# A change to a kernel

A Trainium2 kernel in raw Bass. Each change is traced through the code before it is run; then its result is given, and at the end why.

## The inputs

The reference program's inputs, by name, type and shape:

~~~text
x: float32 [12500, 64]
src: int32 [200000]
dst: int32 [200000]
edge_attr_64: float32 [200000, 64]
edge_weight1: float32 [200000, 1]
L0_gnn_We1: float32 [64, 64]
L0_gnn_be1: float32 [64]
L0_gnn_We2: float32 [64, 64]
L0_gnn_be2: float32 [64]
L0_gnn_Wn1: float32 [128, 128]
L0_gnn_bn1: float32 [128]
L0_gnn_Wn2: float32 [128, 64]
L0_gnn_bn2: float32 [64]
L0_gnn_Ws1: float32 [64, 64]
L0_gnn_bs1: float32 [64]
L0_gnn_Ws2: float32 [64, 64]
L0_gnn_bs2: float32 [64]
~~~

## The kernel

This version passes the check below. Parts that the changes do not touch are left out, as marked.

~~~python
from contextlib import ExitStack
import numpy as np
import concourse.bass as bass
from concourse import mybir
from concourse.alu_op_type import AluOpType as ALU
F32 = mybir.dt.float32
BF16 = mybir.dt.bfloat16
I32 = mybir.dt.int32
U8 = mybir.dt.uint8
ACT = mybir.ActivationFunctionType
AX_X = mybir.AxisListType.X
LN2 = float(np.log(2.0))
P = 128
PAIR = 2 * P
QUAD = 2 * PAIR
HALF = 64
W = 46
RING = 4
ARING = 16
EPS = 1e-5
SHARES = 2
SOON = 2
BRING = 8
ROWS0 = 32
ROWS_EVERY = 16
ROWS_N = 23
ROWS_BEFORE = 22
ROWS_TURN = (16,) * 8
ROWS_FIRST = tuple(sum(ROWS_TURN[:n]) for n in range(len(ROWS_TURN)))
IN_RANGE = "windows' places are the least of N - W and of destinations, which are nodes"
IN_X = "sources are nodes"
def reached(i, n):
    return not isinstance(i, int) or i >= n
def steps(eng, first, last, peel, unroll, body, tail=0):
    start = first + peel
    assert start % unroll == 0
    stop = start + max(0, (last - tail - start) // unroll * unroll)
    for i in range(first, min(start, last)):
        body(i, i % unroll)
    if stop > start:
        with eng.Fori(start, stop - unroll + 1, unroll) as base:
            for u in range(unroll):
                body(base + u, u)
    for i in range(stop, last):
        body(i, i % unroll)
def per_ring(i, u, ring, count):
    if isinstance(i, int):
        return count * (i // ring + 1)
    return (i - u + ring) * (count // ring)
def gnn_layer(nc, x, src, dst, edge_attr, dist, We1, be1, We2, be2, Wn1, bn1, Wn2, bn2,
              Ws1, bs1, Ws2, bs2, out):
    N, D = x.shape
    E = src.shape[0]
    F = 2 * D
    assert D == 64 and F == P and N > P
    PB = 125
    GN = 4 * PB
    NG = N // GN
    NB = 4 * NG
    assert NG * GN == N
    X_GROUPS = [0, 2, 8, 14, 20, NG]
    NS = len(X_GROUPS) - 1
    SB = -(-N // P)
    SB += SB % 2
    NQ = -(-E // QUAD)
    FULL = E // QUAD
    REM = E - FULL * QUAD
    REMP = REM - PAIR
    assert FULL == NQ - 1 and REMP > 0 and PAIR % REMP == 0 and REMP % 64 == 0
    NT = 4 * NQ
    RG = -(-NQ // P)
    RL = NQ - (RG - 1) * P
    assert RG > 1 and RL > 1
    ROW_QUADS = [ROWS0 + ROWS_EVERY * i for i in range(ROWS_N)]
    assert sum(ROWS_TURN) == P and all(n % 4 == 0 for n in ROWS_TURN) and 2 * len(ROWS_TURN) == ROWS_EVERY
    assert ROWS0 % 2 == 0 and ROWS0 >= ROWS_EVERY and ROW_QUADS[-1] < NQ - 4
    STEPS = 8
    NODE0 = 206
    BACK = 4
    EARLY = NG - 3
    TAIL0 = NODE0 + STEPS * EARLY
    assert NODE0 % 2 == 0 and EARLY % 2 == 0 and TAIL0 + STEPS < NQ < TAIL0 + STEPS + 3
    SHARE0 = 4
    SHARE1 = SHARE0 + 4 * (NG - SHARES)
    LATE = 16
    assert SHARES == 2 and SHARE0 % 4 == 0 and SHARE1 % ARING == 0 and SHARE1 < NODE0
    def group_at(s):
        return EARLY + (s - TAIL0) // STEPS, (s - TAIL0) % STEPS
    def rows_of(g):
        return P if g < RG - 1 else RL
    with ExitStack() as ctx:
        ctx.enter_context(nc.allow_non_contiguous_dma(reason="small tables"))
        def sb(name, shape, dt=F32):
            return ctx.enter_context(nc.sbuf_tensor(name, shape, dt))
        def sem(name):
            return ctx.enter_context(nc.semaphore(name))
        rel_tab = nc.dram_tensor("rel_tab", (2, RG * P, PAIR), U8, kind="Internal").ap()
        b_tab = nc.dram_tensor("b_tab", (N, F), F32, kind="Internal").ap()
        w_tab = nc.dram_tensor("w_tab", (1, RG * P * 2), I32, kind="Internal").ap()
        wb_tab = nc.dram_tensor("wb_tab", (1, RG * P * 2), I32, kind="Internal").ap()
# ... lines 101 to 119 left out
        epsb = sb("epsb", [P, 1])
        be1c = sb("be1c", [P, 1])
        bn1c = sb("bn1c", [P, 1])
        bs1c = sb("bs1c", [P, 1])
        neg_b = sb("neg_b", [P, 2])
# ... lines 125 to 160 left out
        lg = sb("lg", [P, 2, QUAD + PAIR])
# ... lines 162 to 167 left out
        dst_i = rows_d[:, :, :].rearrange("p g e -> p (g e)")[:, 0:NT].bitcast(I32)
        row_at = rows_i[0:1, :, :, :].rearrange("p a g e -> p (a g e)")[:, 0:ROWS_N * P]
        gen_flat = sb("gen_flat", [P, 10 * P])
        gen_oh = gen_flat[:, 0:8 * P].rearrange("p (k t w) -> p k t w", k=2, w=P)
# ... lines 172 to 178 left out
        ps = ctx.enter_context(nc.psum_tensor("ps", [P, 8, 512], F32))
        ps_xe, ps_s = ps[:, 4, :], ps[:, 7, :]
        ps_hg = [ps[:, 6, :], ps[:, 5, :]]
        ps_t = [ps[:, 4, 0:2 * PB], ps[:, 5, 0:2 * PB]]
        ps_sh = [ps[0:PB, 0:2, 0:2 * F], ps[0:PB, 2:4, 0:2 * F]]
# ... lines 184 to 190 left out
        ps_s_end = ps[:, 4, :]
        ld_src = [sem(f"ld_src{k}") for k in range(2)]
        ld_x = [sem(f"ld_x{k}") for k in range(NS)]
        ld_soon = sem("ld_soon")
        ld_dst, ld_dist, ld_wn, ld_w, ld_bd, ld_b = (sem(n) for n in (
            "ld_dst", "ld_dist", "ld_wn", "ld_w", "ld_bd", "ld_b"))
        zeroed, rows_filled, consts, iotas, iota_f, dve_chain = (sem(n) for n in (
            "zeroed", "rows_filled", "consts", "iotas", "iota_f", "dve_chain"))
        src_rows, rel_rows, row_t, row_e = (sem(n) for n in ("src_rows", "rel_rows", "row_t", "row_e"))
        rel_ready, rel_stored, rel_begun, w_ready, w_stored, w_loaded = (sem(n) for n in (
            "rel_ready", "rel_stored", "rel_begun", "w_ready", "w_stored", "w_loaded"))
        span_ready, span_t, flag_ready = sem("span_ready"), sem("span_t"), sem("flag_ready")
        acc_zeroed, shifted, bias_mm, bias_ready = (sem(n) for n in ("acc_zeroed", "shifted", "bias_mm", "bias_ready"))
        t_mm, t_e, sh_mm, sh_act, sh_dve = (sem(n) for n in ("t_mm", "t_e", "sh_mm", "sh_act", "sh_dve"))
        sh_st = [sem(f"sh_st{k}") for k in range(SHARES)]
        xg_b, lt_mm, lt_e, ls_mm, ls_b = (sem(n) for n in ("xg_b", "lt_mm", "lt_e", "ls_mm", "ls_b"))
        s_ea = {k: sem(f"s_ea{k}") for k in range(0, RING, 2)}
        s_ga = [sem(f"s_ga{k}") for k in range(ARING)]
        s_bw = {k: sem(f"s_bw{k}") for k in range(0, BRING, 2)}
        s_rel = {k: sem(f"s_rel{k}") for k in range(0, RING, 2)}
        xe_t, xe_e, oht_b, oh_b, z_mm, n_abs, e_abs, n_exp, e_exp, z_ln, hid_b, hg_mm, gc_b, msg_b, sc_mm, flushed = (
            sem(n) for n in ("xe_t", "xe_e", "oht_b", "oh_b", "z_mm", "n_abs", "e_abs", "n_exp", "e_exp", "z_ln", "hid_b",
                             "hg_mm", "gc_b", "msg_b", "sc_mm", "flushed"))
        g_wbc, g_dst, g_idx, g_begun, g_a, g_rel, g_src = (sem(n) for n in (
            "g_wbc", "g_dst", "g_idx", "g_begun", "g_a", "g_rel", "g_src"))
        g_oh, g_mm, g_add = ([sem(f"{n}{k}") for k in range(2)] for n in ("g_oh", "g_mm", "g_add"))
        ld_row, row_ready, wb_ready, wb_stored = (sem(n) for n in ("ld_row", "row_ready", "wb_ready", "wb_stored"))
        handed = sem("handed")
        s_stage = [sem(f"s_stage{k}") for k in range(2)]
        filled, hg_set = sem("filled"), sem("hg_set")
        x_sum, x_two, xc_ready = sem("x_sum"), sem("x_two"), sem("xc_ready")
        h_mm, h_abs, h_relu, h_exp, h_ln, h_b, y_mm, y_add, y_sq, y_sum, y_out, s_out = (sem(n) for n in (
            "h_mm", "h_abs", "h_relu", "h_exp", "h_ln", "h_b", "y_mm", "y_add", "y_sq", "y_sum", "y_out", "s_out"))
        v_eps, v_ln, r_exp, r_sq, r_cor, r_ready = (sem(n) for n in ("v_eps", "v_ln", "r_exp", "r_sq", "r_cor", "r_ready"))
        block = ctx.enter_context(nc.Block())
        def row(v):
            return v.rearrange("(a f) -> a f", a=1)
        def col(v):
            return v.rearrange("(f a) -> f a", a=1)
        def general_of(eng):
            eng.wait_ge(flag_ready, 1)
            return eng.value_load(flag_i[0:1, 0:1], min_val=0, max_val=1)
        def issue_ea(eng, q, u):
            if isinstance(q, int) and q == NQ - 1:
                full = edge_attr[q * QUAD:q * QUAD + PAIR, :].rearrange("(p j) d -> p (j d)", j=2)
                eng.dma_start(ea[:, u, 0, :], full).then_inc(s_ea[u], 16)
                part = edge_attr[q * QUAD + PAIR:E, :].rearrange("(p j) d -> p (j d)", j=2)
                eng.dma_start(ea[0:REMP // 2, u, 1, :], part).then_inc(s_ea[u], 16)
            else:
                two = edge_attr[bass.ds(q * QUAD, 2 * QUAD), :]
                eng.dma_start(ea[:, u:u + 2, :, :].rearrange("p q k c -> p (q k) c"),
                              two.rearrange("(m p j) d -> p m (j d)", p=P, j=2)).then_inc(s_ea[u], 16)
        N_DST = 4
        XCOLS = 3 * RG
        @block.sync
        def _(sp):
            def load_tail(t, to, done):
                sp.dma_start(to[0:RL - 1, RG - 1, :],
                             t[(RG - 1) * P * QUAD:FULL * QUAD].rearrange("(r e) -> r e", e=QUAD)).then_inc(done, 16)
                sp.dma_start(to[RL - 1:RL, RG - 1, 0:PAIR],
                             t[FULL * QUAD:FULL * QUAD + PAIR].rearrange("(r e) -> r e", r=1)).then_inc(done, 16)
                sp.dma_start(to[RL - 1:RL, RG - 1, PAIR:QUAD].rearrange("r (k e) -> r k e", e=REMP),
                             t[FULL * QUAD + PAIR:E].rearrange("(r e) -> r e", r=1).unsqueeze(1).broadcast_to(
                                 [1, PAIR // REMP, REMP])).then_inc(done, 16)
            def head(t, g0, g1):
                return t[g0 * P * QUAD:g1 * P * QUAD].rearrange("(g p e) -> p g e", p=P, e=QUAD)
            ed = dist.rearrange("e a -> (e a)")
            sp.dma_start(srcT[:, 0:4 * SOON].rearrange("p (m j) -> p m j", j=2),
                         src[0:SOON * QUAD].rearrange("(m p j) -> p m j", p=P, j=2)).then_inc(ld_soon, 16)
            sp.dma_start(rows_i[:, 0, 0:1, :], head(src, 0, 1)).then_inc(ld_src[0], 16)
            sp.dma_start(rows_i[:, 1, 0:RG - 1, :], head(dst, 0, RG - 1)).then_inc(ld_dst, 16)
            sp.wait_ge(rows_filled, 1)
            load_tail(dst, rows_i[:, 1], ld_dst)
            def load_ea(q, u):
                if reached(q, RING):
                    sp.wait_ge(xe_t, q - (RING - 2))
                issue_ea(sp, q, u)
            def load_rel(q, u):
                if reached(q, RING):
                    sp.wait_ge(oht_b, q - (RING - 2))
                    sp.sem_inc(rel_begun, 1)
                sp.dma_start(relb[:, u:u + 2, :].rearrange("p q e -> p (q e)"),
                             rel_tab[:, bass.ds(q, 2), :].rearrange("k q e -> k (q e)").unsqueeze(1).broadcast_to(
                                 [2, HALF, 2 * PAIR])).then_inc(s_rel[u], 16)
            def load_bw(q, v, firsts):
                if reached(q, BRING):
                    sp.wait_ge(z_mm, q - (BRING - 2))
                for n, first in enumerate(firsts):
                    sp.dma_start(bw[n % 2 * HALF:n % 2 * HALF + W, v + n // 2, :].bitcast(U8),
                                 b_bytes[bass.ds(first, W * F * 4)].rearrange("(r b) -> r b", b=F * 4)).then_inc(s_bw[v], 16)
            def load_rows(q):
                i, turn = divmod(q - (ROWS0 - ROWS_BEFORE), ROWS_EVERY)
                turn //= 2
                if not (q >= ROWS0 - ROWS_BEFORE and i < ROWS_N):
                    return
                if i == 0 and turn == 0:
                    sp.wait_ge(row_ready, 1)
                if i >= 2 and turn == 0:
                    sp.wait_ge(xe_t, ROW_QUADS[i - 2] + 1)
                first, n = ROWS_FIRST[turn], ROWS_TURN[turn]
                _, places = nc.values_load_multi_w_load_instructions(
                    row_at[:, i * P + first:i * P + first + n], engines=(mybir.EngineType.SP,), min_val=0,
                    max_val=(N - 1) * D * 4, skip_runtime_bounds_check_because=IN_X)
                for r, place in enumerate(places):
                    sp.dma_start(stage[first + r:first + r + 1, i % 2, :].bitcast(U8),
                                 x_bytes[bass.ds(place, D * 4)].rearrange("(r b) -> r b", r=1)).then_inc(s_stage[i % 2], 16)
            def hand_rows(q):
                i = (q - (ROWS0 - 4)) // ROWS_EVERY
                if (q - (ROWS0 - 4)) % ROWS_EVERY or not 0 <= i < ROWS_N:
                    return
                quad = ROW_QUADS[i]
                sp.wait_ge(s_stage[i % 2], P * 16 * (i // 2 + 1))
                sp.wait_ge(xe_t, quad - (ARING - 1))
                sp.dma_start(ga[:, quad % ARING, 1, 1, :], stage[:, i % 2, :]).then_inc(handed, 16)
            def load_x(n):
                some = slice(X_GROUPS[n], X_GROUPS[n + 1])
                sp.dma_start(xs[0:PB, :, :].rearrange("p (g b) d -> p g (b d)", b=4)[:, some, :],
                             x.rearrange("(g p b) d -> p g (b d)", p=PB, b=4)[:, some, :]).then_inc(ld_x[n], 16)
# ... lines 309 to 315 left out
            def store_share(g, slot):
                if isinstance(g, int) and g < SHARES:
                    sp.wait_ge(sh_act, g + 1)
                    sp.wait_ge(sh_dve, g + 1)
                else:
                    sp.wait_ge(ls_b, (g - SHARES) * 4 + 4)
                sp.dma_start(b_tab[bass.ds(g * GN, GN), :].rearrange("(p b) f -> p (b f)", b=4),
                             share[0:PB, slot, :, :].rearrange("p b f -> p (b f)")).then_inc(sh_st[slot], 16)
            def share_stored(half, slot):
                sp.wait_ge(sh_st[slot], half * 16 + 16)
# ... lines 326 to 331 left out
            def fast_step(q, v):
                if v % 2:
                    return
                u = v % RING
                n = 1 if isinstance(q, int) and q == NQ - 1 else 2
                _, firsts = nc.values_load_multi_w_load_instructions(
                    wb_all[0:1, bass.ds(q * 2, 2 * n)], engines=(mybir.EngineType.SP,), min_val=0, max_val=(N - W) * F * 4,
                    skip_runtime_bounds_check_because=IN_RANGE)
                load_rel(q, u)
                load_bw(q, v, firsts)
                load_rows(q)
                hand_rows(q)
            def general_step(q, u):
                if reached(q, 1):
                    sp.wait_ge(g_a, q * 128)
                sp.wait_ge(g_dst, 3)
                sp.wait_ge(ld_soon, 16)
                sp.dma_start(gen_idx[:, 0:4], srcT[:, bass.ds(q * 4, 4)]).then_inc(g_idx, 16)
                sp.dma_start(gen_idx[:, 4:8], dst_i[:, bass.ds(q * 4, 4)]).then_inc(g_idx, 16)
                if u % 2 == 0 and reached(q, RING):
                    load_ea(q, u)
            def store(g):
                sp.wait_ge(y_out, g + 1)
                rows = out[bass.ds(g * GN, GN), :].rearrange("(p b) d -> p (b d)", b=4)
                sp.dma_start(rows, xs[0:PB, bass.ds(g * 4, 4), :].rearrange("p b d -> p (b d)")).then_inc(s_out, 16)
            general = general_of(sp)
            with sp.If(general):
                sp.wait_ge(g_src, 1)
                sp.dma_start(w_bc, w_tab[:, 0:NQ * 2].broadcast_to([P, NQ * 2])).then_inc(g_wbc, 16)
                for n in range(1, NS):
                    load_x(n)
                steps(sp, 0, NQ, RING, RING, general_step, tail=1)
                with sp.Fori(0, EARLY) as g:
                    store(g)
            with sp.Else():
                sp.wait_ge(row_e, XCOLS)
                sp.dma_start(row_at.rearrange("p (i e) -> p i e", e=P),
                             src[(ROWS0 + 1 - ROWS_EVERY) * QUAD:(ROW_QUADS[-1] + 1) * QUAD].rearrange(
                                 "(a i e) -> a i e", a=1, e=ROWS_EVERY * QUAD)[:, :, (ROWS_EVERY - 1) * QUAD + PAIR + 1:ROWS_EVERY * QUAD:2]).then_inc(ld_row, 16)
                for q in range(BRING):
                    fast_step(q, q)
                for n in range(1, NS):
                    load_x(n)
                ahead = NODE0 + STEPS
                for q in range(BRING, NQ):
                    stored, made, node = (q - 12) // 4, (q - 7) // 4, (q - (ahead + STEPS - 1)) // STEPS
                    if q % 4 == 0 and 1 <= stored < NG:
                        share_stored(stored // 2, stored % 2)
                    fast_step(q, q % BRING)
                    if q % 4 == 3 and SHARES <= made < NG:
                        store_share(made, made % 2)
# ... lines 383 to 388 left out
        def _(pool):
            pool.memset(ident[:, :], 0.0).then_inc(consts, 1)
            pool.wait_ge(consts, 1)
            pool.affine_select(out=ident[:, :], in_=ident[:, :], compare_op=ALU.not_equal, fill=1.0,
                               base=0, pattern=[[-1, P]], channel_multiplier=1).then_inc(consts, 1)
            pool.iota(iota_i[:, :], pattern=[[1, P]], base=0, channel_multiplier=0).then_inc(iotas, 1)
            pool.iota(iota_pi[:, :], pattern=[[1, 1]], base=0, channel_multiplier=1).then_inc(iotas, 1)
            def gather(to, idx, t, done, inc=16):
                pool.indirect_dma_start(to[:, t % 2, t // 2, :], None, x,
                                        bass.IndirectOffsetOnAxis(ap=idx[:, t:t + 1], axis=0)).then_inc(done, inc)
            def gather_rows(to, idx, done):
                for t in range(4):
                    gather(to, idx, t, done)
            def fast_step(q):
                if q == 0:
                    pool.wait_ge(ld_soon, 16)
                if q == SOON:
                    pool.wait_ge(row_e, 1)
                if q >= P and q % P == 0:
                    pool.wait_ge(row_e, 2 * RG + q // P + 1)
                if q >= ARING:
                    pool.wait_ge(xe_t, q - (ARING - 1))
                to, idx, done = ga[:, q % ARING], srcT[:, 4 * q:4 * q + 4], s_ga[q % ARING]
                if q in ROW_QUADS:
                    gather(to, idx, 0, done)
                    gather(to, idx, 1, done)
                    pool.wait_ge(handed, 16 * (ROW_QUADS.index(q) + 1))
                    gather(to, idx, 2, done, 32)
                else:
                    gather_rows(to, idx, done)
            def general_step(q, u):
                pool.wait_ge(g_idx, q * 32 + 32)
                if reached(q, 1):
                    pool.wait_ge(xe_t, q)
                pool.sem_inc(g_begun, 1)
                gather_rows(ga[:, 0], gen_idx[:, 0:4], g_a)
                gather_rows(ga[:, 1], gen_idx[:, 4:8], g_a)
            for q in range(ARING):
                fast_step(q)
            general = general_of(pool)
            with pool.If(general):
                for q in range(ARING):
                    pool.wait_ge(s_ga[q], 64)
                pool.wait_ge(g_src, 1)
                steps(pool, 0, NQ, RING, RING, general_step, tail=1)
            with pool.Else():
                for q in range(ARING, NQ):
                    fast_step(q)
        @block.tensor
        def _(pe):
            pe.wait_ge(consts, 2)
            def transpose_rows(k, g, n):
                rows = rows_of(g)
                if n >= 2:
                    pe.wait_ge(row_e, n - 1)
                for t in range(4):
                    first = (t // 2) * PAIR + t % 2
                    mm = pe.transpose(ps[:, 6 + n % 2, t * P:t * P + rows],
                                      rows_f[k][0:rows, g, first:first + PAIR - 1:2], ident[0:rows, 0:rows])
                mm.then_inc(row_t, 1)
            def turn(g):
                pe.wait_ge(ld_x[0], 16)
                for h in range(2):
                    mm = pe.transpose(ps_t[g % 2][:, h * PB:(h + 1) * PB],
                                      xs[0:PB, 4 * g + 2 * h:4 * g + 2 * h + 2, :].rearrange("p c d -> p (c d)"),
                                      ident[0:PB, 0:PB])
                mm.then_inc(t_mm, 1)
            def shares(g):
                pe.wait_ge(t_e, g + 1)
                for h in range(2):
                    for c in range(2):
                        half = slice(c * D, (c + 1) * D)
                        mm = pe.matmul(ps_sh[g % 2][:, c, h * F:(h + 1) * F], xT[half, g % 2, h, :], wn1[half, 1, :],
                                       start=True, stop=True)
                mm.then_inc(sh_mm, 1)
# ... lines 464 to 486 left out
            pe.wait_ge(shifted, 1)
            pe.matmul(ps[:, 7, 0:D], shift[:, 0, :], wn2[:, :], start=True, stop=True)
            pe.matmul(ps[:, 7, D:2 * D], shift[0:D, 1, :], we2s[:, :], start=True, stop=True)
            pe.matmul(ps[:, 7, 2 * D:3 * D], shift[0:D, 2, :], ws2[0:D, :], start=True, stop=True).then_inc(bias_mm, 1)
            pe.wait_ge(bias_ready, 1)
            pe.wait_ge(ld_bd, 16 * 4)
            for hg in ps_hg:
                mm = pe.matmul(hg, ident[:, :], bsum[:, :, :, :].rearrange("p h k d -> p (h k d)"), start=True, stop=True)
            mm.then_inc(hg_set, 1)
            pe.wait_ge(sh_act, SHARES)
            pe.wait_ge(sh_dve, SHARES)
            def transposes(q, v):
                u = v % RING
                pe.wait_ge(s_ea[u - u % 2], per_ring(q, u, RING, 16) + (16 if isinstance(q, int) and q == NQ - 1 else 0))
                pe.wait_ge(s_ga[v], per_ring(q, v, ARING, 64))
                if reached(q, 1):
                    pe.wait_ge(xe_e, q)
                for k in range(2):
                    pe.transpose(ps_xe[:, k * P:(k + 1) * P], ea[:, u, k, :], ident[:, :])
                for j in range(2):
                    mm = pe.transpose(ps_xe[:, PAIR + j * P:PAIR + (j + 1) * P],
                                      ga[:, v, j, :, :].rearrange("p k d -> p (k d)"), ident[:, :])
                mm.then_inc(xe_t, 1)
            def gates_in(u, slot):
                for j in range(2):
                    half = slice(j * D, (j + 1) * D)
                    for k in range(2):
                        mm = pe.matmul(ps[k * D:(k + 1) * D, 2 * (u % 2) + j, PAIR:PAIR + P], we1[half, :],
                                       xe[half, slot, 0, k * P:(k + 1) * P], start=True, stop=True)
                return mm
            def share_turn(s):
                pe.wait_ge(xg_b, s)
                for h in range(2):
                    mm = pe.transpose(ps_lt[:, h, :], xg[0:PB, 2 * h:2 * h + 2, :].rearrange("p c d -> p (c d)"),
                                      ident[0:PB, 0:PB])
                mm.then_inc(lt_mm, 4)
            def share_half(s, h):
                pe.wait_ge(lt_e, s - (2 * h + 1))
                for c in range(2):
                    half = slice(c * D, (c + 1) * D)
                    mm = pe.matmul(ps_lsh[:, c, :], xT[half, 0, h, :], wn1[half, 1, :], start=True, stop=True,
                                   skip_group_check=True)
                mm.then_inc(ls_mm, 2)
            def share_step(s, off):
                if off == 0:
                    share_turn(s)
                if off % 2 == 1:
                    share_half(s, off // 2)
            def front(q, v, node=None, share_off=None):
                u, b = v % RING, v % BRING
                pe.wait_ge(xe_e, q + 1)
                if reached(q, 2):
                    pe.wait_ge(hid_b, q - 1)
                pe.wait_ge(oht_b, q + 1)
                pe.wait_ge(s_bw[b - b % 2], per_ring(q, b, BRING, 64) - (32 if isinstance(q, int) and q == NQ - 1 else 0))
                for end in range(2):
                    for k in range(2):
# ... lines 544 to 550 left out
                if share_off is not None:
                    share_step(q, share_off)
                gates_in(u, u).then_inc(z_mm, 1)
            def mid(q, u, hg):
                pe.wait_ge(hid_b, q + 1)
                pe.wait_ge(filled, q + 1)
                for t in range(4):
                    pe.matmul(hg[:, t * D:(t + 1) * D], hid[:, u % 2, t * P:(t + 1) * P], wn2[:, :],
                              start=False, stop=False, skip_group_check=True)
                gates = hg[:, PAIR:2 * PAIR].rearrange("p (k j d) -> p k j d", k=2, j=2)
                for j in range(2):
                    mm = pe.matmul(gates[:, :, j, :], hid[:, u % 2, QUAD + j * P:QUAD + (j + 1) * P],
                                   we2[:, :].rearrange("p (k d) -> p k d", k=2),
                                   start=False, stop=(j == 1), skip_group_check=True)
                mm.then_inc(hg_mm, 1)
            def back(q, u, sums=ps_s):
                pe.wait_ge(oh_b, q + 1 if isinstance(q, int) and q == NQ - 1 else q + 2)
                pe.wait_ge(msg_b, q + 1)
                if reached(q, 1) and sums is ps_s:
                    pe.wait_ge(flushed, q)
                for j in range(2):
                    for k in range(2):
                        mm = pe.matmul(sums[k * D:(k + 1) * D, 0:W], msg[:, u % 2, 2 * k + j, :],
                                       oh[:, u, 2 * k + j, :], start=(j == 0), stop=(j == 1))
                mm.then_inc(sc_mm, 1)
            def node_hidden(g, hidden_units=ps_h):
                sums = acc[:, bass.ds(g * GN, GN)].rearrange("f (p b) -> f b p", b=4)
                for h in range(2):
                    for c in range(2):
                        mm = pe.matmul(hidden_units[:, c, :], ws1d[:, h, :, :].rearrange("f i d -> f (i d)"), sums[:, 2 * h + c, :],
                                       start=(h == 0), stop=(h == 1), skip_group_check=True)
                mm.then_inc(h_mm, 1)
            def node_out(g, y=ps_y):
                pe.wait_ge(h_b, g + 1)
                if reached(g, 1):
                    pe.wait_ge(y_add, g)
                for c in range(2):
                    mm = pe.matmul(y[:, c, :], hidn[:, c * PB:(c + 1) * PB],
                                   ws2d[:, :, :].rearrange("f h d -> f (h d)"), start=True, stop=True)
                mm.then_inc(y_mm, 1)
            def node_step(s, g, off):
                if off == 0:
                    pe.wait_ge(flushed, s - BACK)
                    node_hidden(g)
                if off == 3:
                    node_out(g)
# ... lines 597 to 610 left out
            def general_step(q, u):
                pe.wait_ge(s_ea[u - u % 2], per_ring(q, u, RING, 16) + (16 if isinstance(q, int) and q == NQ - 1 else 0))
                pe.wait_ge(g_a, q * 128 + 128)
                if reached(q, 1):
                    pe.wait_ge(xe_e, q)
                for k in range(2):
                    pe.transpose(ps_xe[:, k * P:(k + 1) * P], ea[:, u, k, :], ident[:, :])
                for end in range(2):
                    for j in range(2):
                        mm = pe.transpose(ps[:, 4 + end, PAIR + j * P:PAIR + (j + 1) * P],
                                          ga[:, end, j, :, :].rearrange("p k d -> p (k d)"), ident[:, :])
                mm.then_inc(xe_t, 1)
                pe.wait_ge(xe_e, q + 1)
                if reached(q, 2):
                    pe.wait_ge(hid_b, q - 1)
                for end in range(2):
                    for k in range(2):
                        half = slice(k * D, (k + 1) * D)
                        pe.matmul(ps[:, 2 * (u % 2) + k, 0:PAIR], wn1[half, end, :], xe[half, end, 1, :],
                                  start=(end == 0), stop=(end == 1), skip_group_check=True)
                gates_in(u, 0).then_inc(z_mm, 1)
                mid(q, u, ps_hg[0])
                with pe.Fori(0, SB // 2) as b:
                    for k in range(2):
                        pe.wait_ge(msg_b, q + 1)
                        pe.wait_ge(g_oh[k], q * (SB // 2) + b + 1)
                        pe.wait_ge(g_add[1 - k], q * (SB // 2) + b + 1)
# ... lines 638 to 642 left out
            with pe.If(general):
                steps(pe, 0, NQ, RING, RING, general_step, tail=1)
                pe.wait_ge(flushed, NQ)
                with pe.Fori(0, NG) as g:
                    node_hidden(g)
                    node_out(g)
            with pe.Else():
# ... lines 650 to 666 left out
                back(NQ - 3, (NQ - 3) % RING)
                pe.wait_ge(flushed, NQ - 1 - BACK)
                node_hidden(NG - 2, ps_h_end)
                mid(NQ - 1, (NQ - 1) % RING, ps_hg[(NQ - 1) % 2])
                back(NQ - 2, (NQ - 2) % RING)
                node_out(NG - 2, ps_y_end)
                back(NQ - 1, (NQ - 1) % RING, ps_s_end)
                pe.wait_ge(flushed, NQ)
                pe.wait_ge(h_relu, NG - 1)
                node_hidden(NG - 1, ps_h_end)
                node_out(NG - 1, ps_y_end)
        @block.scalar
        def _(act):
            act.preload_act_table_set("sigmoid_and_others")
            def evacuate_rows(to, g, n):
                act.wait_ge(row_t, n + 1)
                rows = rows_of(g)
                tv = to[:, 4 * P * g:4 * (P * g + rows)].rearrange("p (r t) -> p t r", t=4)
                pv = ps[:, 6 + n % 2, :].rearrange("p (t r) -> p t r", t=4)[:, :, 0:rows]
                return tv, pv
# ... lines 687 to 697 left out
            act.dma_start(we2s[:, :], We2).then_inc(ld_w, 16)
            act.dma_start(bn1c[:, :], col(bn1)).then_inc(ld_w, 16)
            for h in range(2):
                half = slice(h * D, (h + 1) * D)
                act.dma_start(be1c[half, :], col(be1)).then_inc(ld_w, 16)
                act.dma_start(bs1c[half, :], col(bs1)).then_inc(ld_w, 16)
                act.dma_start(ws1[half, :], Ws1).then_inc(ld_w, 16)
# ... lines 705 to 712 left out
            for h in range(2):
                ins = act.activation(iota_p[h * HALF:(h + 1) * HALF, :], iota_pi[h * HALF:(h + 1) * HALF, :], ACT.Copy,
                                     bias=float(-HALF * h))
            ins.then_inc(iota_f, 1)
            act.wait_ge(w_ready, 1)
# ... lines 718 to 738 left out
            for r in range(RG):
                tv, pv = evacuate_rows(cutT, r, RG + 1 + r)
                act.activation(tv, pv, ACT.Sigmoid, bias=cutb[:, 0:1], scale=-5.0).then_inc(row_e, 1)
            act.preload_act_table_set("natural_log_exp_and_others")
            for r in range(1, RG):
                tv, pv = evacuate_rows(srcT, r, 2 * RG + r)
                act.copy(tv, pv).then_inc(row_e, 1)
            act.wait_ge(ld_w, 16 * 10)
            act.wait_ge(hg_set, 1)
            def evacuate(q, u):
                act.wait_ge(xe_t, q + 1)
                if reached(q, RING):
                    act.wait_ge(z_mm, q - (RING - 1))
                act.copy(xe[:, u, :, :].rearrange("p h e -> p (h e)"), ps_xe[:, :]).then_inc(xe_e, 1)
            def sizes(q, u):
                act.wait_ge(z_mm, q + 1)
                if reached(q, 2):
                    act.wait_ge(hid_b, q - 1)
                z = ps[:, 2 * (u % 2):2 * (u % 2) + 2, :]
                act.activation(lg[:, u % 2, 0:QUAD].rearrange("p (k e) -> p k e", k=2), z[:, :, 0:PAIR],
                               ACT.Abs, bias=bn1c[:, 0:1]).then_inc(n_abs, 1)
                act.activation(lg[:, u % 2, QUAD:QUAD + PAIR].rearrange("p (j e) -> p j e", j=2), z[:, :, PAIR:PAIR + P],
                               ACT.Abs, bias=be1c[:, 0:1]).then_inc(e_abs, 1)
            def logs(q, u):
                ln_n, ln_e = lg[:, u % 2, 0:QUAD], lg[:, u % 2, QUAD:QUAD + PAIR]
                act.wait_ge(n_abs, q + 1)
                act.activation(ln_n, ln_n, ACT.Exp, scale=-1.0).then_inc(n_exp, 1)
                act.wait_ge(e_abs, q + 1)
                act.activation(ln_e, ln_e, ACT.Exp, scale=-1.0).then_inc(e_exp, 1)
                act.wait_ge(n_exp, q + 1)
                act.activation(ln_n, ln_n, ACT.Ln, bias=1.0)
                act.wait_ge(e_exp, q + 1)
                act.activation(ln_e, ln_e, ACT.Ln, bias=1.0).then_inc(z_ln, 1)
            def fill(q, hg, ring):
                if reached(q, ring):
                    act.wait_ge(msg_b, q - (ring - 1))
                act.copy(hg, bsum[:, :, :, :].rearrange("p h k d -> p (h k d)")).then_inc(filled, 1)
            def share_rows(s):
                act.copy(xg[0:PB, :, :], xs[0:PB, bass.ds(s + 2 - SHARE0 + 4 * SHARES, 4), :]).then_inc(xg_b, 4)
            def share_turned(s):
                act.wait_ge(lt_mm, s)
                act.copy(xT[:, 0, :, :], ps_lt).then_inc(lt_e, 4)
            def load_ea(q, u):
                act.wait_ge(xe_t, q - (RING - 2))
                issue_ea(act, q, u)
            def fast_step(q, u, node=None, share_off=None):
                if isinstance(q, int) and q == 0:
                    evacuate(0, 0)
                    evacuate(1, 1)
                    load_ea(RING, 0)
                sizes(q, u)
                if share_off == 0:
                    share_turned(q)
                if node is not None and node[1] == 0:
                    node_sizes(node[0])
                if not isinstance(q, int) or q + 2 < NQ:
                    evacuate(q + 2, (u + 2) % RING)
                logs(q, u)
                fill(q, ps_hg[u % 2], 2)
                if u % 2 == 1:
                    load_ea(q + RING + 1, (u + 1) % RING)
                if share_off == 2:
                    share_rows(q)
                if node is not None:
                    node_step(*node)
            def general_step(q, u):
                act.wait_ge(xe_t, q + 1)
                act.copy(xe[:, 0, :, :].rearrange("p h e -> p (h e)"), ps_xe[:, :])
                act.copy(xe[:, 1, 1, :], ps[:, 5, PAIR:2 * PAIR]).then_inc(xe_e, 1)
                fill(q, ps_hg[0], 1)
                sizes(q, u)
                logs(q, u)
            def node_sizes(g, z=ps_h):
                act.wait_ge(h_mm, g + 1)
                act.activation(lgn[:, :].rearrange("p (c n) -> p c n", c=2), z, ACT.Abs, bias=bs1c[:, 0:1]).then_inc(h_abs, 1)
                act.activation(reln[:, :].rearrange("p (c n) -> p c n", c=2), z, ACT.Relu, bias=bs1c[:, 0:1]).then_inc(h_relu, 1)
            def node_log(g):
                act.wait_ge(h_abs, g + 1)
                act.activation(lgn[:, :], lgn[:, :], ACT.Exp, scale=-1.0).then_inc(h_exp, 1)
                act.wait_ge(h_exp, g + 1)
                act.activation(lgn[:, :], lgn[:, :], ACT.Ln, bias=1.0).then_inc(h_ln, 1)
            def node_square(g):
                act.wait_ge(y_add, g + 1)
                act.activation(sq[0:PB, :, :], xs[0:PB, bass.ds(g * 4, 4), :], ACT.Square).then_inc(y_sq, 1)
            def node_root(g):
                act.wait_ge(y_sum, g + 1)
                act.activation(lvar[0:PB, :], svar[0:PB, :], ACT.Ln, bias=epsb[0:PB, 0:1], scale=1.0 / D).then_inc(v_ln, 1)
                act.wait_ge(v_ln, g + 1)
                act.activation(rstd[0:PB, :], lvar[0:PB, :], ACT.Exp, scale=-0.5).then_inc(r_exp, 1)
            def node_step(g, off):
                if off == 0:
                    node_log(g)
                if off == 5:
                    node_square(g)
                if off == 6:
                    node_root(g)
# ... lines 835 to 842 left out
            with act.Else():
                for s in range(ARING):
                    if s == SHARE0 - 2:
                        act.wait_ge(ld_x[1], 16)
                    fast_step(s, s % RING, None, s % 4 if s >= 2 else None)
                for n in range(2, NS):
                    act.wait_ge(ld_x[n], 16)
                with act.Fori(ARING, SHARE1 - 7, 4) as s:
                    for u in range(4):
                        fast_step(s + u, u, None, u)
                for s in range(SHARE1 - 4, SHARE1):
                    fast_step(s, s % RING, None, 0 if s % 4 == 0 else None)
                steps(act, SHARE1, NODE0, 0, RING, fast_step)
                with act.Fori(0, EARLY) as g:
                    for u in range(STEPS):
                        fast_step(g * STEPS + (NODE0 + u), (NODE0 + u) % RING, (g, u))
                for q in range(TAIL0, NQ):
                    node = group_at(q) if q < NQ - 1 else None
                    sizes(q, q % RING)
                    if node is not None and node[1] == 0:
                        node_sizes(node[0])
                    if TAIL0 < q < NQ - 1:
                        evacuate(q + 1, (q + 1) % RING)
                    logs(q, q % RING)
                    fill(q, ps_hg[q % 2], 2)
                    if q % 2 == 1 and q + RING + 1 < NQ:
                        load_ea(q + RING + 1, (q + 1) % RING)
                    if node is not None:
                        node_step(*node)
                node_sizes(NG - 2, ps_h_end)
                node_log(NG - 2)
                node_square(NG - 2)
                node_sizes(NG - 1, ps_h_end)
                node_log(NG - 1)
                node_root(NG - 2)
                node_square(NG - 1)
                node_root(NG - 1)
        @block.vector
        def _(dve):
            chain = [0]
            def link(ins):
                chain[0] += 1
                ins.then_inc(dve_chain, 1)
                dve.wait_ge(dve_chain, chain[0])
# ... lines 887 to 971 left out
            def quad_cols(q):
                return bass.ds(q * 4, 4)
            def pick(q, u):
                dve.wait_ge(s_rel[u - u % 2], per_ring(q, u, RING, 16))
                if reached(q, 2):
                    dve.wait_ge(z_mm, q - 1)
                dve.tensor_scalar(ohT[:, u % 2, :], relb[:, u, :], iota_p[:, 0:1], None,
                                  ALU.is_equal).then_inc(oht_b, 1)
            def one_hot(q, u):
                if reached(q, 2):
                    dve.wait_ge(sc_mm, q - 1)
                dve.tensor_tensor(oh[:, u, :, :], ps_iota.unsqueeze(1).broadcast_to([P, 4, W]),
                                  relT[:, quad_cols(q)].unsqueeze(2).broadcast_to([P, 4, W]), ALU.is_equal).then_inc(oh_b, 1)
            def hidden(q, u):
                dve.wait_ge(z_ln, q + 1)
                if reached(q, 2):
                    dve.wait_ge(hg_mm, q - 1)
                dve.scalar_tensor_tensor(
                    out=hid[:, u % 2, 0:QUAD].rearrange("p (k e) -> p k e", k=2),
                    in0=ps[:, 2 * (u % 2):2 * (u % 2) + 2, 0:PAIR], scalar=neg_b[:, 0:1],
                    in1=lg[:, u % 2, 0:QUAD].rearrange("p (k e) -> p k e", k=2), op0=ALU.max, op1=ALU.add)
                dve.scalar_tensor_tensor(
                    out=hid[:, u % 2, QUAD:QUAD + PAIR].rearrange("p (j e) -> p j e", j=2),
                    in0=ps[:, 2 * (u % 2):2 * (u % 2) + 2, PAIR:PAIR + P], scalar=neg_b[:, 1:2],
                    in1=lg[:, u % 2, QUAD:QUAD + PAIR].rearrange("p (j e) -> p j e", j=2), op0=ALU.max, op1=ALU.add).then_inc(hid_b, 1)
            def message(q, u, hg, scattered=sc_mm):
                dve.wait_ge(hg_mm, q + 1)
                dve.tensor_tensor(gcut[:, u % 2, :].rearrange("p (t d) -> p t d", d=D),
                                  hg[:, PAIR:2 * PAIR].rearrange("p (t d) -> p t d", d=D),
                                  cutT[:, quad_cols(q)].unsqueeze(2).broadcast_to([P, 4, D]),
                                  ALU.mult).then_inc(gc_b, 1)
                dve.wait_ge(gc_b, q + 1)
                if scattered is not None:
                    if reached(q, 2):
                        dve.wait_ge(scattered, q - 1)
                dve.tensor_tensor(msg[:, u % 2, :, :].rearrange("p t d -> p (t d)"), hg[:, 0:PAIR],
                                  gcut[:, u % 2, :], ALU.mult).then_inc(msg_b, 1)
            places = [None] * (2 * RING)
            def load_places(q, n):
                _, places[0:2 * n] = nc.values_load_multi_w_load_instructions(
                    w_all[0:1, bass.ds(q * 2, 2 * n)], engines=(mybir.EngineType.DVE,), min_val=0, max_val=N - W,
                    skip_runtime_bounds_check_because=IN_RANGE)
            def flush(q, at, sums=ps_s):
                firsts = places[2 * at:2 * at + 2]
                dve.wait_ge(sc_mm, q + 1)
                if reached(q, 1):
                    dve.wait_ge(flushed, q)
                for k in range(2):
                    half = slice(k * D, (k + 1) * D)
                    ins = dve.tensor_tensor(acc[half, bass.ds(firsts[k], W)], acc[half, bass.ds(firsts[k], W)],
                                            sums[half, 0:W], ALU.add)
                ins.then_inc(flushed, 1)
            def share_half(s, g, half, slot, h):
                dve.wait_ge(ls_mm, s - SHARE0)
                if h == 0:
                    dve.wait_ge(sh_st[slot], half * 16)
                dve.tensor_copy(share[0:PB, slot, 2 * h:2 * h + 2, :], ps_lsh).then_inc(ls_b, 2)
            def fast_step(s, u, node=None, shares=None, at=None):
# ... lines 1030 to 1033 left out
                if shares is not None:
                    dve.wait_ge(z_ln, s)
                    share_half(s, *shares)
                if node is not None and node[1] == 4:
                    dve.wait_ge(z_ln, s)
                    node_add(node[0])
                if not known or 1 <= s <= NQ:
# ... lines 1041 to 1054 left out
            def center(k):
                dve.tensor_reduce(xmean[0:PB, bass.ds(k * 4, 4)], xs[0:PB, bass.ds(k * 4, 4), :], AX_X,
                                  ALU.add).then_inc(x_sum, 1)
                dve.wait_ge(x_sum, k + 1)
                dve.scalar_tensor_tensor(out=xs[0:PB, bass.ds(k * 4, 4), :], in0=xs[0:PB, bass.ds(k * 4, 4), :],
                                         scalar=2.0, in1=bs2r[0:PB, :].unsqueeze(1).broadcast_to([PB, 4, D]),
                                         op0=ALU.mult, op1=ALU.add).then_inc(x_two, 1)
                dve.wait_ge(x_two, k + 1)
                dve.scalar_tensor_tensor(
                    out=xs[0:PB, bass.ds(k * 4, 4), :],
                    in0=xmean[0:PB, bass.ds(k * 4, 4)].unsqueeze(2).broadcast_to([PB, 4, D]),
                    scalar=-2.0 / D, in1=xs[0:PB, bass.ds(k * 4, 4), :], op0=ALU.mult, op1=ALU.add).then_inc(xc_ready, 1)
            def general_step(q, u):
# ... lines 1068 to 1071 left out
                with dve.Fori(0, SB // 2) as b:
                    for k in range(2):
# ... lines 1074 to 1083 left out
                        dve.tensor_tensor(acc[0:D, cols], acc[0:D, cols], ps_s[0:D, 0:P],
                                          ALU.add).then_inc(g_add[k], 1)
                dve.memset(flagf[0:1, 1:2], 0.0).then_inc(flushed, 1)
            def node_hidden(g):
                dve.wait_ge(h_relu, g + 1)
                dve.wait_ge(h_ln, g + 1)
                dve.tensor_tensor(hidn[:, :], reln[:, :], lgn[:, :], ALU.add).then_inc(h_b, 1)
            def node_add(g, y=ps_y):
                dve.wait_ge(y_mm, g + 1)
                dve.wait_ge(xc_ready, g + 1)
                rows = xs[0:PB, bass.ds(g * 4, 4), :].rearrange("p (h c) d -> p c h d", c=2)
                dve.tensor_tensor(rows, y.rearrange("p c (h d) -> p c h d", h=2), rows, ALU.add).then_inc(y_add, 1)
            def node_sum(g):
                dve.wait_ge(y_sq, g + 1)
                dve.tensor_reduce(svar[0:PB, :], sq[0:PB, :, :], AX_X, ALU.add).then_inc(y_sum, 1)
                dve.wait_ge(y_sum, g + 1)
                dve.tensor_scalar(veps[0:PB, :], svar[0:PB, :], 1.0 / D, EPS, ALU.mult, ALU.add).then_inc(v_eps, 1)
            def node_scale(g):
                y, a, c = rstd[0:PB, :], rsq[0:PB, :], rcor[0:PB, :]
                dve.wait_ge(r_exp, g + 1)
                dve.scalar_tensor_tensor(out=a, in0=y, scalar=-0.5, in1=y, op0=ALU.mult, op1=ALU.mult).then_inc(r_sq, 1)
                dve.wait_ge(r_sq, g + 1)
                dve.wait_ge(v_eps, g + 1)
                dve.tensor_tensor(c, a, veps[0:PB, :], ALU.mult).then_inc(r_cor, 1)
                dve.wait_ge(r_cor, g + 1)
                dve.scalar_tensor_tensor(out=a, in0=c, scalar=1.5, in1=y, op0=ALU.add, op1=ALU.mult).then_inc(r_ready, 1)
                dve.wait_ge(r_ready, g + 1)
                rows = xs[0:PB, bass.ds(g * 4, 4), :]
                dve.tensor_tensor(rows, rows, a.unsqueeze(2).broadcast_to([PB, 4, D]), ALU.mult).then_inc(y_out, 1)
            def node_step(g, off):
                if off == 2:
                    node_hidden(g)
                if off == 6:
                    node_sum(g)
                if off == 7:
                    node_scale(g)
# ... lines 1120 to 1151 left out
                def four_steps(k, half, slot, last, this):
                    for u in range(RING):
                        shares = None
                        if u == 0 and last:
                            shares = (k, half - (1 - slot), 1 - slot, 1)
                        if u == 2 and this:
                            shares = (k + 1, half, slot, 0)
                        fast_step(k * RING + u, u, None, shares, None if isinstance(k, int) else u)
                    center(k - 1)
# ... lines 1161 to 1191 left out
_INS = ["x", "src", "dst", "edge_attr_64", "edge_weight1"] + [
    "L0_gnn_" + n for n in ("We1", "be1", "We2", "be2", "Wn1", "bn1", "Wn2", "bn2", "Ws1", "bs1", "Ws2", "bs2")]
def kernel(**inputs):
# ... lines 1195 to 1200 left out
    for name in _INS:
        a = _np.ascontiguousarray(inputs[name])
        arrays[f"in_{name}_dram"] = a
        args.append(nc.dram_tensor(f"in_{name}_dram", a.shape, _mybir.dt.from_np(a.dtype), kind="ExternalInput").ap())
    n, d = inputs["x"].shape
    out = nc.dram_tensor("out_0_dram", (n, d), _mybir.dt.float32, kind="ExternalOutput").ap()
# ... lines 1207 to 1210 left out
~~~

## The check

Each version is built for the chip and then run in the instruction-level simulator with its race detector on. The run must end, and the outputs must be finite and agree with the reference within bounds. A version can fail by a data race, a semaphore race, a deadlock, NaN or inf, wrong values, a read of memory that it has not written, or a refusal by the build. The simulator fills memory that was never written with NaN and refuses most reads of bytes that still belong to an earlier tile.

## Change 1, to the kernel above

~~~diff
--- before.py
+++ after.py
@@ -21,9 +21,9 @@
 SHARES = 2
 SOON = 2
 BRING = 8
-ROWS0 = 32
+ROWS0 = 80
 ROWS_EVERY = 16
-ROWS_N = 23
+ROWS_N = 20
 ROWS_BEFORE = 22
 ROWS_TURN = (16,) * 8
 ROWS_FIRST = tuple(sum(ROWS_TURN[:n]) for n in range(len(ROWS_TURN)))
@@ -73,7 +73,7 @@
     assert RG > 1 and RL > 1
     ROW_QUADS = [ROWS0 + ROWS_EVERY * i for i in range(ROWS_N)]
     assert sum(ROWS_TURN) == P and all(n % 4 == 0 for n in ROWS_TURN) and 2 * len(ROWS_TURN) == ROWS_EVERY
-    assert ROWS0 % 2 == 0 and ROWS0 >= ROWS_EVERY and ROW_QUADS[-1] < NQ - 4
+    assert ROWS0 % ARING == 0 and ROWS_EVERY == ARING and ROWS0 >= ROWS_EVERY and ROW_QUADS[-1] < NQ - 4
     STEPS = 8
     NODE0 = 206
     BACK = 4
@@ -208,8 +208,8 @@
         s_ga = [sem(f"s_ga{k}") for k in range(ARING)]
         s_bw = {k: sem(f"s_bw{k}") for k in range(0, BRING, 2)}
         s_rel = {k: sem(f"s_rel{k}") for k in range(0, RING, 2)}
-        xe_t, xe_e, oht_b, oh_b, z_mm, n_abs, e_abs, n_exp, e_exp, z_ln, hid_b, hg_mm, gc_b, msg_b, sc_mm, flushed = (
-            sem(n) for n in ("xe_t", "xe_e", "oht_b", "oh_b", "z_mm", "n_abs", "e_abs", "n_exp", "e_exp", "z_ln", "hid_b",
+        xe_t, xe_e, oht_b, oh_b, z_mm, z_abs, z_exp, z_ln, hid_b, hg_mm, gc_b, msg_b, sc_mm, flushed = (
+            sem(n) for n in ("xe_t", "xe_e", "oht_b", "oh_b", "z_mm", "z_abs", "z_exp", "z_ln", "hid_b",
                              "hg_mm", "gc_b", "msg_b", "sc_mm", "flushed"))
         g_wbc, g_dst, g_idx, g_begun, g_a, g_rel, g_src = (sem(n) for n in (
             "g_wbc", "g_dst", "g_idx", "g_begun", "g_a", "g_rel", "g_src"))
@@ -285,6 +285,7 @@
                     return
                 if i == 0 and turn == 0:
                     sp.wait_ge(row_ready, 1)
+                    sp.sem_inc(handed, ROWS0 - 2 * ARING)
                 if i >= 2 and turn == 0:
                     sp.wait_ge(xe_t, ROW_QUADS[i - 2] + 1)
                 first, n = ROWS_FIRST[turn], ROWS_TURN[turn]
@@ -412,7 +413,6 @@
                 if q in ROW_QUADS:
                     gather(to, idx, 0, done)
                     gather(to, idx, 1, done)
-                    pool.wait_ge(handed, 16 * (ROW_QUADS.index(q) + 1))
                     gather(to, idx, 2, done, 32)
                 else:
                     gather_rows(to, idx, done)
@@ -499,6 +499,8 @@
                 u = v % RING
                 pe.wait_ge(s_ea[u - u % 2], per_ring(q, u, RING, 16) + (16 if isinstance(q, int) and q == NQ - 1 else 0))
                 pe.wait_ge(s_ga[v], per_ring(q, v, ARING, 64))
+                if v == 0 and (not isinstance(q, int) or q in ROW_QUADS):
+                    pe.wait_ge(handed, q - ARING)
                 if reached(q, 1):
                     pe.wait_ge(xe_e, q)
                 for k in range(2):
@@ -756,19 +758,15 @@
                     act.wait_ge(hid_b, q - 1)
                 z = ps[:, 2 * (u % 2):2 * (u % 2) + 2, :]
                 act.activation(lg[:, u % 2, 0:QUAD].rearrange("p (k e) -> p k e", k=2), z[:, :, 0:PAIR],
-                               ACT.Abs, bias=bn1c[:, 0:1]).then_inc(n_abs, 1)
+                               ACT.Abs, bias=bn1c[:, 0:1])
                 act.activation(lg[:, u % 2, QUAD:QUAD + PAIR].rearrange("p (j e) -> p j e", j=2), z[:, :, PAIR:PAIR + P],
-                               ACT.Abs, bias=be1c[:, 0:1]).then_inc(e_abs, 1)
+                               ACT.Abs, bias=be1c[:, 0:1]).then_inc(z_abs, 1)
+            def exps(q, u):
+                act.wait_ge(z_abs, q + 1)
+                act.activation(lg[:, u % 2, :], lg[:, u % 2, :], ACT.Exp, scale=-1.0).then_inc(z_exp, 1)
             def logs(q, u):
-                ln_n, ln_e = lg[:, u % 2, 0:QUAD], lg[:, u % 2, QUAD:QUAD + PAIR]
-                act.wait_ge(n_abs, q + 1)
-                act.activation(ln_n, ln_n, ACT.Exp, scale=-1.0).then_inc(n_exp, 1)
-                act.wait_ge(e_abs, q + 1)
-                act.activation(ln_e, ln_e, ACT.Exp, scale=-1.0).then_inc(e_exp, 1)
-                act.wait_ge(n_exp, q + 1)
-                act.activation(ln_n, ln_n, ACT.Ln, bias=1.0)
-                act.wait_ge(e_exp, q + 1)
-                act.activation(ln_e, ln_e, ACT.Ln, bias=1.0).then_inc(z_ln, 1)
+                act.wait_ge(z_exp, q + 1)
+                act.activation(lg[:, u % 2, :], lg[:, u % 2, :], ACT.Ln, bias=1.0).then_inc(z_ln, 1)
             def fill(q, hg, ring):
                 if reached(q, ring):
                     act.wait_ge(msg_b, q - (ring - 1))
@@ -793,8 +791,9 @@
                     node_sizes(node[0])
                 if not isinstance(q, int) or q + 2 < NQ:
                     evacuate(q + 2, (u + 2) % RING)
+                exps(q, u)
+                fill(q, ps_hg[u % 2], 2)
                 logs(q, u)
-                fill(q, ps_hg[u % 2], 2)
                 if u % 2 == 1:
                     load_ea(q + RING + 1, (u + 1) % RING)
                 if share_off == 2:
@@ -807,6 +806,7 @@
                 act.copy(xe[:, 1, 1, :], ps[:, 5, PAIR:2 * PAIR]).then_inc(xe_e, 1)
                 fill(q, ps_hg[0], 1)
                 sizes(q, u)
+                exps(q, u)
                 logs(q, u)
             def node_sizes(g, z=ps_h):
                 act.wait_ge(h_mm, g + 1)
@@ -863,8 +863,9 @@
                         node_sizes(node[0])
                     if TAIL0 < q < NQ - 1:
                         evacuate(q + 1, (q + 1) % RING)
+                    exps(q, q % RING)
+                    fill(q, ps_hg[q % 2], 2)
                     logs(q, q % RING)
-                    fill(q, ps_hg[q % 2], 2)
                     if q % 2 == 1 and q + RING + 1 < NQ:
                         load_ea(q + RING + 1, (q + 1) % RING)
                     if node is not None:
~~~

### Trace

1. The diff, in order.
 - Constants: `ROWS0` 32 to 80, `ROWS_N` 23 to 20. They feed `ROW_QUADS`, `row_at`, `load_rows`, `hand_rows` and the `src` slice.
 - Assert: `ROWS0 % ARING == 0 and ROWS_EVERY == ARING`.
 - Semaphores: `n_abs, e_abs, n_exp, e_exp` become `z_abs, z_exp`.
 - SP `load_rows`: `sp.sem_inc(handed, ROWS0 - 2 * ARING)` at the first turn.
 - Pool `fast_step`: the wait on `handed` is removed.
 - PE `transposes`: a wait on `handed` is added for `v == 0`.
 - ACT `sizes`, `exps`, `logs`: one Exp and one Ln over 768 columns of `lg`.
 - ACT order: `fill` moves between `exps` and `logs` in the fast step and the tail; `exps` is added to the general step.

2. Sizes. `SHARE1 = 4 + 4 * (NG - 2)` must be a multiple of 16 below 206, and `ROW_QUADS[-1]`, 384 before and after (32 + 16·22, 80 + 16·19), must be under NQ − 4. With NG = 25: SHARE1 = 96, TAIL0 = 206 + 8·22 = 382, and NQ is 391 or 392. These fit every printed assert and are used below as the likely sizes.

3. Is the reloaded row table the right one? The slice starts at (80 + 1 − 16)·512 = 65·512 and ends at 385·512, which is 320 quads = 20·16. The inner slice takes the odd entries of the last pair of each sixteenth quad, so i = 0 is quad 80. `row_at` shrinks to 2560 columns with `ROWS_N`. Closed.

4. When do rows load and get handed over? `load_rows` starts at q = 80 − 22 = 58; even q from 58 to 72 are the eight turns. `hand_rows` acts at q = 76, which is even, with `v = 4`, so it is reached. The last: i = 19 loads at 362 to 376 and is handed at 380 for quad 384. Staging slot reuse at i = 2 waits `xe_t >= 81`, after the slot's user. Closed.

5. Does removing the Pool wait leave slot [1, 1] unguarded? The gathers t = 0, 1, 2 write `[0,0]`, `[1,0]`, `[0,1]`; the hand-over DMA writes `[1,1]`. The increments 16 + 16 + 32 still total 64. The DMA waits `xe_t >= quad - 15`, so the previous occupant has been transposed. The reader now needs both `s_ga` and `handed`. At q = 80 it wants 80 − 16 = 64, and the count is 48 + 16. At q = 96 it wants 80 = 48 + 32. At q = 384 it wants 368 = 48 + 320. The hand-over for 96 waits `xe_t >= 81`, which follows PE's wait for 64, so two hand-overs cannot share a count. The data side closes.

6. Which quads take the new wait? `if v == 0 and (not isinstance(q, int) or q in ROW_QUADS)`: an integer q is filtered, but a q from a hardware loop is not. In a loop, every q with slot 0 waits for q − 16: q = 32 wants 16, q = 48 wants 32, q = 64 wants 48. No row is handed for those quads, so only the 48 from `sp.sem_inc` can serve them.

7. When does that 48 arrive? It sits under `if i == 0 and turn == 0`, so SP executes it in its step q = 58. SP's loop is a Python loop issuing in program order. The same step runs first:
 - `load_rel(58)`: `sp.wait_ge(oht_b, 56)`.
 - `load_bw(58)`: `sp.wait_ge(z_mm, 52)`.
 `z_mm` rises once per PE `gates_in` in `front`, so 52 requires PE to have finished `front(51)`.

8. Can PE get to `front(51)` without the increment? If its loop transposes quad 32 with a symbolic q, PE stops at `handed >= 16` with `handed` at 0. `front(32)` needs `xe_e >= 33`, from ACT's evacuation of quad 32, which needs `xe_t >= 33`, which PE has not issued. `z_mm` then stays at most 32. SP stops even earlier, at the first even q with q − 6 above that count (about q = 40), and never reaches 58. Quad 48 gives the same cycle: `z_mm` at most 48, below 52. Quad 64 would be harmless, since 52 is reachable before it. So it is a cycle PE → `handed` → SP step 58 → `z_mm` → PE, provided the symbolic loop covers quad 32 or 48.

9. Does it cover them? PE's fast loops are in the omitted lines 650 to 666, so this is not certain. Printed evidence: `per_ring(q, v, ARING, 64)` has a symbolic branch, here with a ring of 16, so `transposes` likely runs under a hardware loop unrolled by 16. ACT runs its first 16 steps as integers and then `act.Fori(ARING, SHARE1 - 7, 4)`; the assert `SHARE1 % ARING == 0` matches a 16-unrolled PE loop over 16 to 96. ACT evacuates q + 2 in step q, so such a loop would transpose 32, 48, 64, 80 and 96 symbolically. The form of the change points the same way: were all symbolic quads at least 80, waiting for `q - (ROWS0 - ARING)` would need no extra increment. The offset keeps the wait nonnegative from q = 16, which suggests earlier symbolic quads exist.

10. ACT. Is the first Abs complete when `exps` passes `z_abs >= q + 1`? Only the second Abs increments. The Trainium skill's PSUM page calls the ScalarE queue strict FIFO, and both Abs run on it in order; the earlier pair of Ln used the same single signal on the second. The Exp covers 768 columns of `lg[:, u % 2, :]`, exactly 512 + 256, all written by the two Abs. Exp and Ln are in place and joined by `z_exp`; DVE's `hidden` still waits `z_ln`. Bias 1.0 and scale −1.0 are unchanged. Closed.

11. Can `fill` before `logs` block? `fill(q)` waits `msg_b >= q - 1`, that is message q − 2, whose `hidden` needs `z_ln >= q - 1` and whose `mid` needs `filled >= q - 1`; both come from earlier ACT steps. It would block only if DVE issued `hidden(q)` before `message(q - 2)`; that order is in a partly omitted step and no printed line shows it. The `msg_b` wait still guards the bank's last reader. In the general step `fill` already preceded `sizes`, and `exps` now precedes `logs`, so `z_exp` is met. No fault found.

12. Weighing. The arithmetic of `handed`, the slot ownership and the ACT merge hold. The fault is the placement of the 48: it is issued in SP's step 58, while symbolic PE quads 32 and 48 need part of it first. If the omitted PE loop starts at 16, as the printed loops suggest, the stop is certain on every schedule. If PE's early quads are all integers, the change passes. A hang is the more likely forecast.

Verdict before the run: it deadlocks (chance of passing: 29 in 100).

### Result

The version deadlocked.

~~~text
DeadlockException: Deadlock detected!
simulate(): machine quiescent with 5 timeline(s) still parked — deadlock:
  Core 0: PE waits for SP, SP waits for DVE, DVE waits for PE.
  The program has branches, so an instruction said to be still to come may never run.
  Core 0: PE is stuck at I-18886 (EventSemaphore, just before kernel.py:507): handed (Sem204) is 0 and must be >= 16. SP I-796 (EventSemaphore, just before kernel.py:292) would add 48, but comes 88 instructions after I-586, where SP is stuck; 20 more instructions would add to it.
  Core 0: SP is stuck at I-586 (EventSemaphore, just before kernel.py:272): oht_b (Sem175) is 33 and must be >= 34. DVE I-23413 (TensorScalarPtr, kernel.py:979) adds 1 on each pass of its loop, and DVE is stuck in that loop at I-25376; 36 more instructions would add to it.
  Core 0: DVE is stuck at I-25376 (FusedRegOps, just before kernel.py:984): sc_mm (Sem185) is 27 and must be >= 28. PE I-18354 (Matmult, kernel.py:575) adds 1 on each pass of its loop, and PE is stuck in that loop at I-18886; 73 more instructions would add to it.
  Core 0: ACT is stuck at I-21641 (EventSemaphore, just before kernel.py:754): xe_t (Sem173) is 32 and must be >= 33. PE I-18343 (Matmult, kernel.py:509) adds 1 on each pass of its loop, and PE is stuck in that loop at I-18886; 68 more instructions would add to it.
  Core 0: PL is stuck at I-12596 (RegisterMove, just before kernel.py:398): xe_t (Sem173) is 32 and must be >= 33. PE I-18343 (Matmult, kernel.py:509) adds 1 on each pass of its loop, and PE is stuck in that loop at I-18886; 68 more instructions would add to it.
~~~

## Trying a fix

Steps 6 to 8 found it: PE, in its loop at quad 32, needs `handed` >= 16 at 0, and SP's 48 lies 88 instructions beyond I-586, where `oht_b` is 33 of 34. The 48 must precede every SP wait that depends on PE's loop.

~~~diff
--- before.py
+++ after.py
@@ -286,5 +286,4 @@
                 if i == 0 and turn == 0:
                     sp.wait_ge(row_ready, 1)
-                    sp.sem_inc(handed, ROWS0 - 2 * ARING)
                 if i >= 2 and turn == 0:
                     sp.wait_ge(xe_t, ROW_QUADS[i - 2] + 1)
@@ -370,4 +369,5 @@
                              src[(ROWS0 + 1 - ROWS_EVERY) * QUAD:(ROW_QUADS[-1] + 1) * QUAD].rearrange(
                                  "(a i e) -> a i e", a=1, e=ROWS_EVERY * QUAD)[:, :, (ROWS_EVERY - 1) * QUAD + PAIR + 1:ROWS_EVERY * QUAD:2]).then_inc(ld_row, 16)
+                sp.sem_inc(handed, ROWS0 - 2 * ARING)
                 for q in range(BRING):
                     fast_step(q, q)
~~~

The 48 now precedes SP's first fast step, so loop quads 32, 48 and 64 find it. Quad 80 still needs 64, hence its hand-over; those DMAs are issued after the increment in SP's program order, so the earlier waits stay race-free. Steps 58 and 76 should be reachable before PE stops at 80. The remaining risk is `fill` before `logs` in the partly omitted node and tail steps, which the first run never reached. Chance of passing: 85 in 100.

The patched version passed the check.

The run confirms that issuing the 48 before SP's fast steps removes the cycle; the patched version was not run on a chip. The patch cures the fault and gives up no part of the change. "Must precede every SP wait that depends on PE's loop" is too strong: SP had passed its `oht_b` wait for q = 34, so waits on progress that PE makes before its `handed` wait for quad 32 may come first. The change's other hunks were not tested alone.

## Why change 1 failed

A wait is fatal when its increment sits behind waits that need the waiter's progress past that same wait. The rule follows from the code and the simulator's message. Before the change, in the printed lines only Pool waited on `handed`, for integer quads in `ROW_QUADS`, so no quad without a handed row needed a count. These are ordinary semaphore waits, so a chip would hang too (not run).

The trace in hindsight. Step 8 decided it, with step 6 naming the symbolic q that escapes the filter. One detail in step 8 is wrong: stopping at "about q = 40" counts only `z_mm`. SP stops in `load_rel` at q = 36, where q − 2 is the 34 it wants of `oht_b`, and the link back to PE runs through DVE's wait on `sc_mm`.

Step 9 rested on PE loop lines that are left out; the failing run settles that doubt for quad 32. That quads 48 and 64 also run in that loop, as the fix assumes, still rests on those lines. Step 11 left the DVE order open. The patched version keeps the same `fill` order and passes, so no such block arises in the simulator.

The counts in step 5 hold: 48 + 16 = 64 at quad 80 and 48 + 320 = 368 at quad 384.

To carry over. When a wait moves into a hardware-unrolled loop and filler increments cover trips with no real event, check that no wait ahead of the filler on its engine needs, directly or through other engines, progress past the first wait that needs the filler.
